# Moving the four-way accumulator sum of the node phase from a Pool and Vector split to Pool alone, with the first chunk summed on Vector

A Trainium2 kernel in raw Bass, reviewed for correctness before it was run.

## The reference

~~~python
import numpy as np
import jax
import jax.numpy as jnp
def _softmax(x, axis=-1):
    return jax.nn.softmax(x, axis=axis)
def _gelu(x):
    return jax.nn.gelu(x, approximate=True)
def _silu(x):
    return jax.nn.silu(x)
def _sigmoid(x):
    return jax.nn.sigmoid(x)
def _layernorm(x, axis=-1, eps=1e-05):
    m = jnp.mean(x, axis=axis, keepdims=True)
    v = jnp.var(x, axis=axis, keepdims=True)
    return (x - m) / jnp.sqrt(v + eps)
def _scatter_add(tgt, idx, src, axis=0):
    return tgt.at[idx].add(src)
def _segment_sum(src, seg, n):
    return jax.ops.segment_sum(src, seg, n)
kernel_name = 'mk_gnn_preln_d2_gnn_r8_74a6dc'
def setup_inputs(seed: int=0):
    np.random.seed(seed)
    _w = jnp.asarray
    def _rec_inputs():
        import jax
        import jax.numpy as jnp
        _gk = jax.random.key(seed)
        x = -0.0003713 + 1 * jax.random.normal(jax.random.fold_in(_gk, 1), (12500, 128), jnp.float32)
        src = jax.random.randint(jax.random.fold_in(_gk, 2), (200000,), 0, 12500, jnp.int32)
        dst = jax.random.randint(jax.random.fold_in(_gk, 3), (200000,), 0, 12500, jnp.int32)
        _o = jnp.argsort(dst, stable=True)
        src = src[_o]
        dst = dst[_o]
        edge_attr_128 = -6.47781e-05 + 0.999943 * jax.random.normal(jax.random.fold_in(_gk, 12), (200000, 128), jnp.float32)
        edge_weight = jax.random.uniform(jax.random.fold_in(_gk, 14), (200000,), jnp.float32, 0.0, 1)
        return (x, src, dst, edge_attr_128, edge_weight)
    x, src, dst, edge_attr_128, edge_weight = _rec_inputs()
    def _L0_gnn_setup():
        import jax, jax.numpy as jnp
        import numpy as np
        LN_EPS = 1e-05
        key = jax.random.key(seed)
        ks = jax.random.split(key, 10)
        N, E, D = (12500, 200000, 128)
        node_feats = jax.random.normal(ks[0], (N, D), dtype=jnp.float32)
        edge_feats = jax.random.normal(ks[1], (E, D), dtype=jnp.float32)
        edge_index = jax.random.randint(ks[2], (2, E), 0, N, dtype=jnp.int64)
        s1 = 1.0 / np.sqrt(D)
        s2 = 1.0 / np.sqrt(2 * D)
        W1 = jax.random.uniform(ks[3], (D, 2 * D), jnp.float32, -s1, s1)
        b1 = jax.random.uniform(ks[4], (2 * D,), jnp.float32, -s1, s1)
        gamma = jnp.ones((2 * D,), jnp.float32)
        beta = jnp.zeros((2 * D,), jnp.float32)
        W2 = jax.random.uniform(ks[5], (2 * D, D), jnp.float32, -s2, s2)
        b2 = jax.random.uniform(ks[6], (D,), jnp.float32, -s2, s2)
        eps = jnp.zeros((1,), jnp.float32)
        return {'node_feats': node_feats, 'edge_feats': edge_feats, 'edge_index': edge_index, 'num_nodes': N, 'eps': eps, 'W1': W1, 'b1': b1, 'gamma': gamma, 'beta': beta, 'W2': W2, 'b2': b2}
    _L0_gnn_all = _L0_gnn_setup()
    _L0_gnn_in = {k: v for k, v in _L0_gnn_all.items() if k in ('eps', 'W1', 'b1', 'gamma', 'beta', 'W2', 'b2')}
    del _L0_gnn_all
    def _L1_gnn_setup():
        import jax, jax.numpy as jnp
        import numpy as np
        N_NODES = 12500
        N_EDGES = 75000
        D_FEAT = 128
        key = jax.random.key(seed)
        k1, k2, k3, k4 = jax.random.split(key, 4)
        features = jax.random.normal(k1, (N_NODES, D_FEAT), dtype=jnp.float32)
        edge_weight = jax.random.uniform(k2, (N_EDGES,), dtype=jnp.float32)
        edge_src = jax.random.randint(k3, (N_EDGES,), 0, N_NODES)
        edge_dst = jax.random.randint(k4, (N_EDGES,), 0, N_NODES)
        return {'features': features, 'edge_weight': edge_weight, 'edge_src': edge_src, 'edge_dst': edge_dst}
    _L1_gnn_all = _L1_gnn_setup()
    _L1_gnn_in = {k: v for k, v in _L1_gnn_all.items() if k in ()}
    del _L1_gnn_all
    return {'x': x, 'src': src, 'dst': dst, 'edge_attr_128': edge_attr_128, 'edge_weight': edge_weight, 'L0_gnn_eps': _L0_gnn_in['eps'], 'L0_gnn_W1': _L0_gnn_in['W1'], 'L0_gnn_b1': _L0_gnn_in['b1'], 'L0_gnn_gamma': _L0_gnn_in['gamma'], 'L0_gnn_beta': _L0_gnn_in['beta'], 'L0_gnn_W2': _L0_gnn_in['W2'], 'L0_gnn_b2': _L0_gnn_in['b2']}
def reference(x, src, dst, edge_attr_128, edge_weight, L0_gnn_eps, L0_gnn_W1, L0_gnn_b1, L0_gnn_gamma, L0_gnn_beta, L0_gnn_W2, L0_gnn_b2):
    import jax
    import jax.numpy as jnp
    def _L0_gnn_ref(node_feats, edge_feats, edge_index, num_nodes, eps, W1, b1, gamma, beta, W2, b2):
        import jax, jax.numpy as jnp
        import numpy as np
        LN_EPS = 1e-05
        message = jax.nn.relu(node_feats[edge_index[1]] + edge_feats)
        message_reduce = jax.ops.segment_sum(message, edge_index[0], num_segments=num_nodes)
        h = (1.0 + eps) * node_feats + message_reduce
        h1 = h @ W1 + b1
        mu = jnp.mean(h1, axis=-1, keepdims=True)
        var = jnp.mean(jnp.square(h1 - mu), axis=-1, keepdims=True)
        h1 = (h1 - mu) * jax.lax.rsqrt(var + LN_EPS) * gamma + beta
        return jax.nn.relu(h1) @ W2 + b2
    def _L1_gnn_ref(features, edge_weight, edge_src, edge_dst):
        import jax, jax.numpy as jnp
        import numpy as np
        N_NODES = 12500
        N_EDGES = 75000
        D_FEAT = 128
        n = features.shape[0]
        msgs = edge_weight[:, None] * features[edge_src]
        agg = jax.ops.segment_sum(msgs, edge_dst, num_segments=n)
        deg = jax.ops.segment_sum(jnp.ones_like(edge_weight), edge_dst, num_segments=n)
        return jnp.where(deg[:, None] > 0, agg, features)
    edge_index = jnp.stack([src, dst])
    h = jnp.maximum(_layernorm(x, axis=-1), 0.0)
    x = x + _L0_gnn_ref(h, edge_attr_128, edge_index, 12500, L0_gnn_eps, L0_gnn_W1, L0_gnn_b1, L0_gnn_gamma, L0_gnn_beta, L0_gnn_W2, L0_gnn_b2)
    h = jnp.maximum(_layernorm(x, axis=-1), 0.0)
    x = x + _L1_gnn_ref(h, edge_weight, src, dst)
    return x
_drawn_inputs = setup_inputs
def setup_inputs(seed=0):
    import zlib
    import numpy as np
    out = dict(_drawn_inputs(seed))
    spreads = {'L0_gnn_gamma': (1.0, 0.2), 'L0_gnn_beta': (0.0, 0.1)}
    factors = {'L0_gnn_b1': 8.0}
    for name, (base, spread) in spreads.items():
        noise = np.random.default_rng([zlib.crc32(name.encode()), seed]).standard_normal(out[name].shape)
        drawn = base * np.exp(spread * noise) if base else spread * noise
        out[name] = jnp.asarray(drawn.astype(out[name].dtype))
    for name, factor in factors.items():
        out[name] = (out[name] * factor).astype(out[name].dtype)
    return out
~~~

## The kernel before

This version passed the check below.

Parts that the change does not touch are left out, as marked.

~~~python
from contextlib import ExitStack
import concourse.bass as bass
from concourse import mybir
P = 128
D = 128
H = 256
TILES = 4
SUPER = P * TILES
SUPERS = 4
GROUP = SUPER * SUPERS
WIN = 64
CHUNK = 7
TURN = -1
MOMENTS = 1
SECOND = CHUNK + 4
MOMENTS2 = SECOND + 1
H2 = MOMENTS2 + CHUNK
SUM_AHEAD = -3
LN_EPS = 1e-5
ALU = mybir.AluOpType
ACT = mybir.ActivationFunctionType
AX_X = mybir.AxisListType.X
F32 = mybir.dt.float32
BF16 = mybir.dt.bfloat16
I32 = mybir.dt.int32
def build(nc, x, src, dst, edge_attr, edge_weight, eps, W1, b1, gamma, beta, W2, b2, out):
    N = x.shape[0]
    E = src.shape[0]
    NJ = -(-N // P)
    NP = NJ * P
    full_parts, rest_nodes = N // NJ, N % NJ
    DUMP = NP
    chunks = NJ // CHUNK
    assert full_parts >= 96 and full_parts < P
    assert NJ % (2 * CHUNK) == 0 and chunks >= 10
    windows = -(-N // WIN)
    G = E // GROUP
    rest = E % GROUP
    assert G >= 2 and rest % TILES == 0 and rest
    tail = [P] * (rest // SUPER) + ([rest % SUPER // TILES] if rest % SUPER else [])
    supers = SUPERS * G + len(tail)
    ROWS = G + 1
    assert ROWS <= P
    widths = [P] * SUPERS
    def view_nodes(t):
        return t.rearrange("(p j) d -> p (j d)", j=NJ)
    def started(value):
        return not isinstance(value, int) or value > 0
    with ExitStack() as ctx:
        def dram(name, shape, dt):
            return nc.dram_tensor(name, shape, dt).ap()
        def sb(name, shape, dt=F32):
            return ctx.enter_context(nc.sbuf_tensor(name, shape, dt))
        def sem(name):
            return ctx.enter_context(nc.semaphore(name))
        h_dram = dram("h_scratch", [NP + WIN, D], F32)
        h2_dram = dram("h2_scratch", [NP, D], F32)
        acc_dram = [dram(f"acc_scratch{t}", [NP + P, D], F32) for t in range(TILES)]
        deg_dram = dram("deg_scratch", [NP], F32)
        X = sb("X", [P, NJ * D])
        src_col = sb("src_col", [P, ROWS * 16])
        rel_col = sb("rel_col", [P, ROWS * 16])
        w_col = sb("w_col", [P, ROWS * 16])
        bases = sb("bases", [1, ROWS * SUPERS], I32)
        ident = sb("ident", [P, P])
        ident_b = sb("ident_b", [P, P], BF16)
        earlier = sb("earlier", [P, P])
        lane = sb("lane", [P, WIN])
# ... lines 69 to 127 left out
        scatter_idx = area(SUPERS * TILES).bitcast(I32).rearrange("p (c t) -> p c t", c=SUPERS)
        accs = area(2 * TILES * CHUNK * D, True).rearrange("p (b r n) -> p b r n", b=2, r=TILES)
        nodes = area(2 * CHUNK * D).rearrange("p (b n) -> p b n", b=2)
        nodesT = area(2 * D).rearrange("p (b d) -> p b d", b=2)
        h1 = area(2 * CHUNK * H).rearrange("p (b j f) -> p b j f", b=2, j=CHUNK)
# ... lines 133 to 144 left out
        base_col = sb("base_col", [P, SUPERS])
        bank = [ctx.enter_context(nc.psum_tensor(f"bank{b}", [P, 512], F32)) for b in range(8)]
        dst_bc, src_bc, gath_ps, sum_ps = bank[0:2], bank[2:4], bank[4:6], bank[6:8]
        nodesT_ps, h1_ps, hnT_ps, mlp_ps = bank[0:2], bank[2:4], bank[4:6], bank[6:8]
        agg_ps, deg_ps = bank[0:2], bank[2:4]
        idx_loaded = sem("idx_loaded")
        idx_zeroed = sem("idx_zeroed")
        const_ready = sem("const_ready")
        weights_loaded = sem("weights_loaded")
        x_zeroed = sem("x_zeroed")
        x_loaded = sem("x_loaded")
        prep = sem("prep")
        REL_MADE, WAY_OUT_MADE, FLAG_MADE, ROWS_MADE, PARTS_MADE = 2, 6, 8, 12, 19
        way_out_turned = sem("way_out_turned")
        flag_spread = sem("flag_spread")
        h_made = sem("h_made")
        eps1_ready = sem("eps1_ready")
        eh_ready = sem("eh_ready")
        sums_added = sem("sums_added")
        pool_turns = sem("pool_turns")
        dve_turns = sem("dve_turns")
        rel_cut = sem("rel_cut")
        flag_ready = sem("flag_ready")
        col_turned = sem("col_turned")
        col_ready = sem("col_ready")
        zeros_ready = sem("zeros_ready")
        cleared = sem("cleared")
        ln_stats = sem("ln_stats")
        ln_mv = sem("ln_mv")
        ln_std = sem("ln_std")
        ln_rstd = sem("ln_rstd")
        ln_nmr = sem("ln_nmr")
        h_stored = [sem(f"h_stored{b}") for b in range(2)]
        eh_stored = [sem(f"eh_stored{b}") for b in range(2)]
        ea_landed = [sem(f"ea_landed{c}") for c in range(SUPERS)]
        hwin_landed = [sem(f"hwin_landed{c}") for c in range(SUPERS)]
        dst_spread = sem("dst_spread")
        src_spread = sem("src_spread")
        onehotT_ready = sem("onehotT_ready")
        h_gathered = sem("h_gathered")
        h_added = sem("h_added")
        message_ready = sem("message_ready")
        same_ready = sem("same_ready")
        before_ready = sem("before_ready")
        dump_ready = sem("dump_ready")
        scatter_idx_ready = sem("scatter_idx_ready")
        merged = sem("merged")
        summed_ready = sem("summed_ready")
        scattered = [sem(f"scattered{t}") for t in range(TILES)]
        accs_landed = [sem(f"accs_landed{b}") for b in range(2)]
        pool_summed = sem("pool_summed")
        nodes_ready = sem("nodes_ready")
        nodes_turned = sem("nodes_turned")
        nodesT_ready = sem("nodesT_ready")
        h1_done = sem("h1_done")
        h1_ready = sem("h1_ready")
        mlp_stats = sem("mlp_stats")
        mlp_mv = sem("mlp_mv")
        mlp_std = sem("mlp_std")
        mlp_rstd = sem("mlp_rstd")
        mlp_nmr = sem("mlp_nmr")
        hn_ready = sem("hn_ready")
        hn_turned = sem("hn_turned")
        reluT_ready = sem("reluT_ready")
        mlp_done = sem("mlp_done")
        b2_added = sem("b2_added")
        x1_ready = sem("x1_ready")
        ln2_stats = sem("ln2_stats")
        ln2_mv = sem("ln2_mv")
        ln2_std = sem("ln2_std")
        ln2_rstd = sem("ln2_rstd")
        ln2_nmr = sem("ln2_nmr")
        h2_ready = sem("h2_ready")
        h2_stored = [sem(f"h2_stored{b}") for b in range(2)]
        agg_zeroed = sem("agg_zeroed")
        deg_zeroed = sem("deg_zeroed")
        gather_idx_ready = sem("gather_idx_ready")
        gathered_landed = [sem(f"gathered_landed{c}") for c in range(SUPERS)]
        weighted = sem("weighted")
        rel_shifted = sem("rel_shifted")
        onehot_ready = sem("onehot_ready")
        agg_done = sem("agg_done")
        agg_added = sem("agg_added")
        deg_stored = sem("deg_stored")
        deg_loaded = sem("deg_loaded")
        no_edge_ready = sem("no_edge_ready")
        h2_loaded = [sem(f"h2_loaded{b}") for b in range(4)]
        agg_copied = sem("agg_copied")
        agg_turned = sem("agg_turned")
        agg_out = sem("agg_out")
        own_ready = sem("own_ready")
        result_ready = sem("result_ready")
        stored = sem("stored")
        CONSTS = 11
        CLEARS = TILES + 2 + (TILES - 2) * chunks
        WEIGHTS = 7
        def part_cuts(n):
            cut = n // 16 * 16
            return [(a, b) for a, b in ((0, cut), (cut, n)) if b > a]
        node_cuts = [(a, b, NJ) for a, b in part_cuts(full_parts)]
        if rest_nodes:
# ... lines 246 to 263 left out
        def over_turns(turn):
# ... lines 265 to 276 left out
            return run
        def lagging(turn, lag):
            m, b, t = turn
            chunk, j = divmod(t - lag, CHUNK)
# ... lines 281 to 283 left out
            return [(m + pair, b, j)]
        def number(m, b, j=0):
            return CHUNK * (2 * m + b) + j, (CHUNK * b + j) % 2
        def over_windows(eng, nw, step):
# ... lines 288 to 296 left out
        def _(sp):
# ... lines 298 to 370 left out
            def load_accs(m, b):
                q = 2 * m + b
                if started(q - 1):
                    sp.wait_ge(nodes_ready, q - 1)
                for t in range(TILES):
                    sp.dma_start(accs[:, b, t, :], view_nodes(acc_dram[t][0:NP, :])[
                        :, bass.ds(q * CHUNK * D, CHUNK * D)]).then_inc(accs_landed[b], 16)
            def store_h2(m, b):
                q = 2 * m + b
# ... lines 380 to 419 left out
            sp.wait_ge(stored, 16 * (len(part_cuts(full_parts)) * chunks // 2 + (rest_nodes > 0)))
        @block.gpsimd
        def _(pool):
            for rows in (dst_i, src_i, w_rows):
                nc.gpsimd.memset(rows, 0).then_inc(idx_zeroed, 1)
            nc.gpsimd.memset(zeros, 0.0).then_inc(zeros_ready, 1)
            nc.gpsimd.memset(ident[:, :], 0.0).then_inc(const_ready, 1)
            nc.gpsimd.memset(earlier[:, :], 1.0).then_inc(const_ready, 1)
            nc.gpsimd.memset(ones[:, :], 1.0).then_inc(const_ready, 1)
            nc.gpsimd.memset(ln_eps[:, :], LN_EPS).then_inc(const_ready, 1)
            nc.gpsimd.iota(lane[:, :], pattern=[[1, WIN]], base=0, channel_multiplier=0,
                           allow_small_or_imprecise_dtypes=True).then_inc(const_ready, 1)
            nc.gpsimd.iota(win_node[:, :], pattern=[[WIN, windows]], base=0, channel_multiplier=1,
                           allow_small_or_imprecise_dtypes=True).then_inc(const_ready, 1)
            nc.gpsimd.iota(win_first[:, :], pattern=[[WIN, windows]], base=0, channel_multiplier=0,
                           allow_small_or_imprecise_dtypes=True).then_inc(const_ready, 1)
            nc.gpsimd.iota(dump_col[:, :], pattern=[[0, 1]], base=DUMP, channel_multiplier=1,
                           allow_small_or_imprecise_dtypes=True).then_inc(const_ready, 1)
            pool.wait_ge(const_ready, 8)
            nc.gpsimd.affine_select(out=ident[:, :], in_=ident[:, :], compare_op=ALU.not_equal, fill=1.0,
                                    base=0, pattern=[[-1, P]], channel_multiplier=1).then_inc(const_ready, 1)
            nc.gpsimd.affine_select(out=earlier[:, :], in_=earlier[:, :], compare_op=ALU.is_ge, fill=0.0,
                                    base=-1, pattern=[[-1, P]], channel_multiplier=1).then_inc(const_ready, 1)
            pool.wait_ge(const_ready, 10)
            nc.gpsimd.tensor_copy(ident_b[:, :], ident[:, :]).then_inc(const_ready, 1)
            pool.wait_ge(prep, REL_MADE)
            nc.gpsimd.affine_select(out=rel_f, in_=rel_f, compare_op=ALU.is_ge, fill=0.0, base=E - 1,
                                    pattern=[[-1, GROUP]], channel_multiplier=-GROUP).then_inc(rel_cut, 1)
            pool.wait_ge(weights_loaded, 16 * WEIGHTS)
            def add_b2(m):
                for b in range(2):
                    q = 2 * m + b
                    pool.wait_ge(h_made, q + 1)
                    at = bass.ds(q * CHUNK * D, CHUNK * D)
                    nc.gpsimd.tensor_tensor(
                        X[:, at].rearrange("p (j d) -> p j d", d=D), X[:, at].rearrange("p (j d) -> p j d", d=D),
                        b2_bc[:, :].rearrange("p (a d) -> p a d", a=1).to_broadcast([P, CHUNK, D]),
                        ALU.add).then_inc(b2_added, 1)
            over_chunks(pool, add_b2)
            pool.wait_ge(cleared, 16 * CLEARS)
            for b in range(2):
                pool.wait_ge(eh_stored[b], 16 * (chunks // 2))
            def scatter(k, parts):
                for c, n in enumerate(parts):
                    i = SUPERS * k + c
                    pool.wait_ge(scatter_idx_ready, i + 1)
                    pool.wait_ge(summed_ready, i + 1)
                    for t in range(TILES):
                        if started(i):
                            pool.wait_ge(scattered[t], 16 * i)
                        pool.sem_inc(pool_turns, 1)
                        nc.gpsimd.indirect_dma_start(
                            acc_dram[t], bass.IndirectOffsetOnAxis(scatter_idx[0:n, c, t:t + 1], 0),
                            summed[0:n, c % 2, t, :], None, compute_op=ALU.add).then_inc(scattered[t], 16)
            over_groups(pool, scatter)
            def sum_three(m, b):
                q = 2 * m + b
                pool.wait_ge(accs_landed[b], 16 * TILES * (m + 1))
                nc.gpsimd.tensor_tensor(accs[:, b, 2, :], accs[:, b, 2, :], accs[:, b, 3, :], ALU.add).then_inc(
                    pool_summed, 1)
                pool.wait_ge(pool_summed, 2 * q + 1)
                nc.gpsimd.tensor_tensor(accs[:, b, 1, :], accs[:, b, 1, :], accs[:, b, 2, :], ALU.add).then_inc(
                    pool_summed, 1)
            def norm(m, b):
                pool.wait_ge(mlp_nmr, 2 * m + b + 1)
                pool.sem_inc(pool_turns, 1)
                for j in range(CHUNK):
                    nc.gpsimd.tensor_scalar(h1[:, b, j, :], h1[:, b, j, :], rstd[:, b, j:j + 1],
                                            nmr[:, b, j:j + 1], ALU.mult, ALU.add).then_inc(hn_ready, 1)
            sum_three(0, 0)
            sum_three(0, 1)
            sum_three(1, 0)
            with pool.Fori(0, chunks // 2 - 2) as m:
                norm(m, 0)
                sum_three(m + 1, 1)
                norm(m, 1)
                sum_three(m + 2, 0)
            norm(chunks // 2 - 2, 0)
            sum_three(chunks // 2 - 1, 1)
            norm(chunks // 2 - 2, 1)
            for b in range(2):
                norm(chunks // 2 - 1, b)
            for b in range(2):
                pool.wait_ge(h2_stored[b], 16 * (chunks // 2))
            def gathers(nw):
                def group(k, parts):
                    for c, n in enumerate(parts):
                        i = SUPERS * k + c
                        pool.wait_ge(gather_idx_ready, i + 1)
                        if started(i - SUPERS + 1):
                            pool.wait_ge(agg_done, (i - SUPERS + 1) * nw)
                        pool.sem_inc(pool_turns, 1)
                        for t in range(TILES):
                            nc.gpsimd.indirect_dma_start(
                                gathered[0:n, c, t, :], None, h2_dram,
                                bass.IndirectOffsetOnAxis(gather_idx[0:n, c, t:t + 1], 0)).then_inc(gathered_landed[c], 16)
                over_groups(pool, group)
            both_ways(pool, gathers)
            pool.wait_ge(no_edge_ready, 1)
            def own(f, places):
                for b in range(places):
                    q = 4 * f + b
                    pool.wait_ge(h2_loaded[b], 16 * (f + 1))
                    nc.gpsimd.tensor_tensor(
                        h2_in[:, b, :, :], h2_in[:, b, :, :],
                        no_edge[:, bass.ds(q * CHUNK, CHUNK)].rearrange("p (j a) -> p j a", a=1).to_broadcast(
                            [P, CHUNK, D]), ALU.mult).then_inc(own_ready, 1)
            own(0, 4)
            with pool.Fori(1, chunks // 4) as f:
                own(f, 4)
            if chunks % 4:
                own(chunks // 4, chunks % 4)
        @block.tensor
        def _(pe):
            pe.wait_ge(const_ready, CONSTS)
            pe.wait_ge(prep, WAY_OUT_MADE)
            nc.tensor.transpose(bank[0][0:1, 0:P], spread[:, 3:4], ident[:, :]).then_inc(way_out_turned, 1)
            pe.wait_ge(prep, FLAG_MADE)
            nc.tensor.matmul(bank[1][:, 0:1], ones[0:1, :], flag_f[:, :], start=True, stop=True).then_inc(
                flag_spread, 1)
            pe.wait_ge(prep, ROWS_MADE)
            n = 0
            for rows in (src_f, rel_f, w_rows):
                for c in range(SUPERS):
                    if n >= 2:
                        pe.wait_ge(col_ready, n - 1)
                    for t in range(TILES):
                        last = nc.tensor.transpose(bank[2 + n % 2][:, t * P:(t + 1) * P],
                                                   rows[:, c * SUPER + t:(c + 1) * SUPER:TILES], ident[:, :])
# ... lines 549 to 612 left out
            def turn_nodes(m, b, j):
                n, s = number(m, b, j)
                if j == 0:
                    pe.wait_ge(nodes_ready, 2 * m + b + 1)
                if started(n - 1):
                    pe.wait_ge(nodesT_ready, n - 1)
                nc.tensor.transpose(nodesT_ps[s][:, 0:P], nodes[:, b, j * D:(j + 1) * D],
                                    ident[:, :]).then_inc(nodes_turned, 1)
            def first_product(m, b, j):
                n, s = number(m, b, j)
                pe.wait_ge(nodesT_ready, n + 1)
                if started(n - 1):
# ... lines 625 to 627 left out
            def turn_hn(m, b, j):
                n, s = number(m, b, j)
                pe.wait_ge(hn_ready, n + 1)
                if started(n - 1):
# ... lines 632 to 636 left out
            def second_product(m, b, j):
                n, s = number(m, b, j)
                pe.wait_ge(reluT_ready, 2 * (n + 1))
                if started(n - 1):
# ... lines 641 to 645 left out
            def turn(*at):
                for node in lagging(at, TURN):
                    turn_nodes(*node)
                for node in lagging(at, SECOND - 1):
                    turn_hn(*node)
                for node in lagging(at, 0):
                    first_product(*node)
                for node in lagging(at, SECOND):
                    second_product(*node)
            turn_nodes(0, 0, 0)
# ... lines 656 to 691 left out
        def _(act):
# ... lines 693 to 739 left out
            def turned_nodes(m, b, j):
                n, s = number(m, b, j)
                act.wait_ge(nodes_turned, n + 1)
                if started(n - 1):
                    act.wait_ge(h1_done, n - 1)
                nc.scalar.copy(nodesT[:, s, :], nodesT_ps[s][:, 0:P]).then_inc(nodesT_ready, 1)
            def turned_hn(m, b, j):
                n, s = number(m, b, j)
                act.wait_ge(hn_turned, n + 1)
                if started(n - 1):
# ... lines 750 to 754 left out
            def first_std(m, b):
                act.wait_ge(mlp_mv, number(m, b)[0] + CHUNK)
                nc.scalar.activation(std[:, b, :], mv[:, b, :, 1], ACT.Sqrt, bias=ln_eps[:, 0:1]).then_inc(
                    mlp_std, 1)
            def second_std(m, b):
                act.wait_ge(ln2_mv, number(m, b)[0] + CHUNK)
                nc.scalar.activation(std2[:, :], mv2[:, :, 1], ACT.Sqrt, bias=ln_eps[:, 0:1]).then_inc(ln2_std, 1)
            def make_h2(m, b, j):
                n, _ = number(m, b, j)
                if j == 0:
                    act.wait_ge(ln2_nmr, 2 * m + b + 1)
# ... lines 766 to 770 left out
            def turn(*at):
                for node in lagging(at, TURN):
                    turned_nodes(*node)
                for node in lagging(at, SECOND - 1):
                    turned_hn(*node)
                for m, b, j in lagging(at, MOMENTS):
                    if j == CHUNK - 1:
                        first_std(m, b)
                for m, b, j in lagging(at, MOMENTS2):
                    if j == CHUNK - 1:
                        second_std(m, b)
                for node in lagging(at, H2):
                    make_h2(*node)
            half = aggT_words // 2
# ... lines 785 to 819 left out
        def _(dve):
# ... lines 821 to 836 left out
            prep_step(nc.vector.tensor_reduce(spread[:, 1:2], rel_f, AX_X, ALU.min))
            prep_step(nc.vector.tensor_scalar(spread[:, 2:3], spread[:, 0:1], float(1 - WIN), None, ALU.add))
            prep_step(nc.vector.scalar_tensor_tensor(out=spread[:, 3:4], in0=spread[:, 1:2], scalar=-1.0,
                                                     in1=spread[:, 2:3], op0=ALU.mult, op1=ALU.max))
# ... lines 841 to 863 left out
            dve.wait_ge(weights_loaded, 16 * WEIGHTS)
            nc.vector.tensor_scalar(eps_col[:, :], eps_col[:, :], 1.0, None, ALU.add).then_inc(eps1_ready, 1)
            dve.wait_ge(x_loaded, 16 * len(node_cuts))
            def norm_x(m):
# ... lines 868 to 896 left out
            def messages(nw):
# ... lines 898 to 901 left out
                def merge_plan(c, n, i):
                    b = c % 2
                    dve.wait_ge(src_spread, i + 1)
                    if started(i - 1):
                        dve.wait_ge(merged, i - 1)
                    nc.vector.tensor_tensor(
                        same[0:n, b, :, 0:n],
                        src_bc[b][0:n, 0:n * TILES].rearrange("p (e t) -> p t e", t=TILES),
                        src_col[0:n, cols(i)].rearrange("p (t a) -> p t a", a=1).to_broadcast([n, TILES, n]),
                        ALU.is_equal).then_inc(same_ready, 1)
                    dve.wait_ge(same_ready, i + 1)
                    for t in range(TILES):
                        nc.vector.tensor_tensor_reduce(
                            out=masked[0:n, b, t, 0:n], in0=same[0:n, b, t, 0:n], in1=earlier[0:n, 0:n], scale=1.0,
                            scalar=0.0, op0=ALU.mult, op1=ALU.add,
                            accum_out=before[0:n, b, t:t + 1]).then_inc(before_ready, 1)
                    dve.wait_ge(before_ready, TILES * (i + 1))
                    nc.vector.tensor_scalar(dump_or_0[0:n, b, :], before[0:n, b, :], 1.0, dump_col[0:n, 0:1],
                                            ALU.min, ALU.mult).then_inc(dump_ready, 1)
                    dve.wait_ge(dump_ready, i + 1)
                    if started(i - 1):
                        dve.wait_ge(summed_ready, i - 1)
                    nc.vector.tensor_tensor(scatter_idx[0:n, c, :], dump_or_0[0:n, b, :], src_col[0:n, cols(i)],
                                            ALU.max).then_inc(scatter_idx_ready, 1)
                def add_h(c, n, k, i, step):
                    dve.wait_ge(ea_landed[c], 16 * (k + 1))
                    dve.wait_ge(h_gathered, step + 1)
                    if nw > 1 and started(step):
                        dve.wait_ge(h_added, step)
                    nc.vector.tensor_tensor(ea[0:n, c, :, :], ea[0:n, c, :, :], gath_ps[c % 2][0:n, :].rearrange(
                        "p (t d) -> p t d", t=TILES), ALU.add).then_inc(h_added, 1)
                def group(k, parts):
                    for c, n in enumerate(parts):
                        i = SUPERS * k + c
                        dve.wait_ge(dst_spread, i + 1)
                        if nw == 1:
                            one_hot(c, n, i, i, 0)
                            merge_plan(c, n, i)
                            add_h(c, n, k, i, i)
                        else:
                            merge_plan(c, n, i)
                            with dve.Fori(0, nw) as w:
                                one_hot(c, n, i, i * nw + w, w)
                                add_h(c, n, k, i, i * nw + w)
                over_groups(dve, group)
            both_ways(dve, messages)
            for t in range(TILES):
                dve.wait_ge(scattered[t], 16 * supers)
            dve.wait_ge(b2_added, chunks)
            nc.vector.memset(aggT[:, 0:aggT_words // 2], 0.0).then_inc(agg_zeroed, 1)
            def sum_all(m, b):
                dve.wait_ge(pool_summed, 2 * (2 * m + b + 1))
                if started(2 * m + b - 1):
                    dve.wait_ge(nodes_turned, number(m, b)[0] - CHUNK)
                nc.vector.tensor_tensor(nodes[:, b, :], accs[:, b, 0, :], accs[:, b, 1, :], ALU.add).then_inc(
                    nodes_ready, 1)
            def first_product(m, b, j):
                n, s = number(m, b, j)
                dve.wait_ge(h1_done, n + 1)
                if started(n - 2 * CHUNK + 1):
                    dve.wait_ge(hn_turned, n - 2 * CHUNK + 1)
                nc.vector.tensor_tensor(h1[:, b, j, :], h1_ps[s][:, 0:H], b1_bc[:, :], ALU.add).then_inc(h1_ready, 1)
            def first_stats(m, b, j):
                dve.wait_ge(h1_ready, number(m, b, j)[0] + 1)
                nc.vector.bn_stats(stats[:, b, j, :], h1[:, b, j, :]).then_inc(mlp_stats, 1)
            def first_moments(m, b):
                dve.wait_ge(mlp_stats, number(m, b)[0] + CHUNK)
                dve.sem_inc(dve_turns, 1)
                for j in range(CHUNK):
                    nc.vector.bn_aggr(mv[:, b, j, :], stats[:, b, j, :]).then_inc(mlp_mv, 1)
            def first_norm(m, b):
                q = 2 * m + b
                dve.wait_ge(mlp_std, q + 1)
                nc.vector.reciprocal(rstd[:, b, :], std[:, b, :]).then_inc(mlp_rstd, 1)
                dve.wait_ge(mlp_rstd, q + 1)
                nc.vector.scalar_tensor_tensor(out=nmr[:, b, :], in0=mv[:, b, :, 0], scalar=-1.0,
                                               in1=rstd[:, b, :], op0=ALU.mult, op1=ALU.mult).then_inc(mlp_nmr, 1)
            def second_product(m, b, j):
                n, s = number(m, b, j)
                own = X[:, bass.ds(n * D, D)]
                dve.wait_ge(mlp_done, n + 1)
                nc.vector.tensor_tensor(own, own, mlp_ps[s][:, 0:D], ALU.add).then_inc(x1_ready, 1)
            def second_stats(m, b, j):
                n, _ = number(m, b, j)
                dve.wait_ge(x1_ready, n + 1)
                dve.sem_inc(dve_turns, 1)
                nc.vector.bn_stats(stats2[:, j, :], X[:, bass.ds(n * D, D)]).then_inc(ln2_stats, 1)
            def second_moments(m, b):
                dve.wait_ge(ln2_stats, number(m, b)[0] + CHUNK)
                dve.sem_inc(dve_turns, 1)
                for j in range(CHUNK):
                    nc.vector.bn_aggr(mv2[:, j, :], stats2[:, j, :]).then_inc(ln2_mv, 1)
            def second_norm(m, b):
                q = 2 * m + b
                dve.wait_ge(ln2_std, q + 1)
                if started(q - 1):
                    dve.wait_ge(h2_ready, number(m, b)[0] - CHUNK)
                nc.vector.reciprocal(rstd2[:, b, :], std2[:, :]).then_inc(ln2_rstd, 1)
                dve.wait_ge(ln2_rstd, q + 1)
                nc.vector.scalar_tensor_tensor(out=nmr2[:, b, :], in0=mv2[:, :, 0], scalar=-1.0,
                                               in1=rstd2[:, b, :], op0=ALU.mult, op1=ALU.mult).then_inc(ln2_nmr, 1)
            def turn(*at):
                first_whole = [(m, b) for m, b, j in lagging(at, MOMENTS) if j == CHUNK - 1]
                second_whole = [(m, b) for m, b, j in lagging(at, MOMENTS2) if j == CHUNK - 1]
                for chunk in first_whole:
                    first_moments(*chunk)
                for chunk in second_whole:
                    second_moments(*chunk)
                for node in lagging(at, 0):
                    first_product(*node)
                for node in lagging(at, SECOND):
                    second_product(*node)
                for chunk in first_whole:
                    first_norm(*chunk)
                for node in lagging(at, 0):
                    first_stats(*node)
                for node in lagging(at, SECOND):
                    second_stats(*node)
                for chunk in second_whole:
                    second_norm(*chunk)
                for m, b, j in lagging(at, SUM_AHEAD):
                    if j == 0:
                        sum_all(m, b)
            sum_all(0, 0)
            over_turns(turn)(dve)
            for b in range(2):
                dve.wait_ge(h2_stored[b], 16 * (chunks // 2))
            dve.wait_ge(agg_zeroed, 2)
            dve.wait_ge(deg_zeroed, 1)
            def one_hot(b, n, rel):
                nc.vector.tensor_tensor(
                    onehot[0:n, b, :, :],
                    lane[0:n, :].rearrange("p (a v) -> p a v", a=1).to_broadcast([n, TILES, WIN]),
                    rel.rearrange("p (t a) -> p t a", a=1).to_broadcast([n, TILES, WIN]),
                    ALU.is_equal).then_inc(onehot_ready, 1)
            def add_sums(b, step, base):
                at = bass.ds(base, WIN)
                dve.wait_ge(agg_done, step + 1)
                if started(step):
                    dve.wait_ge(sums_added, 2 * step)
                nc.vector.tensor_tensor(aggT[:, at], aggT[:, at], agg_ps[b][:, 0:WIN], ALU.add).then_inc(
                    sums_added, 1)
                nc.vector.tensor_tensor(deg[:, at], deg[:, at], deg_ps[b][0:1, 0:WIN], ALU.add).then_inc(
                    sums_added, 1)
            def sums(nw):
                def group(k, parts):
                    for c, n in enumerate(parts):
                        i = SUPERS * k + c
                        if nw == 1:
                            if started(i - 1):
                                dve.wait_ge(agg_done, i - 1)
                            one_hot(c % 2, n, rel_col[0:n, cols(i)])
                            if started(i):
                                add_sums((c - 1) % 2, i - 1, dve.value_load(
                                    bases[0:1, bass.ds(i - 1, 1)], min_val=0, max_val=N - 1))
                        else:
                            with dve.Fori(0, nw) as w:
                                nc.vector.tensor_scalar(rel_win[0:n, :], rel_col[0:n, cols(i)],
                                                        win_first[0:n, bass.ds(w, 1)], None,
                                                        ALU.subtract).then_inc(rel_shifted, 1)
                                dve.wait_ge(rel_shifted, i * nw + w + 1)
                                one_hot(c % 2, n, rel_win[0:n, :])
                                add_sums(c % 2, i * nw + w, w * WIN)
                over_groups(dve, group)
                if nw == 1:
                    last = supers - 1
                    add_sums((len(tail) - 1) % 2, last, dve.value_load(
                        bases[0:1, last:last + 1], min_val=0, max_val=N - 1))
                dve.wait_ge(sums_added, 2 * supers * nw)
            both_ways(dve, sums)
            dve.sem_inc(agg_added, 1)
            dve.wait_ge(deg_loaded, 16)
            nc.vector.tensor_scalar(no_edge[:, :], deg_nodes[:, :], 0.0, None, ALU.is_equal).then_inc(no_edge_ready, 1)
            dve.wait_ge(no_edge_ready, 1)
            def results(f, places):
                for pair in range(0, places, 2):
                    for b in (pair, pair + 1):
                        q = 4 * f + b
                        dve.wait_ge(agg_turned, q + 1)
                        for j0, j1 in ((0, 4), (4, CHUNK)):
                            own = X[:, bass.ds((q * CHUNK + j0) * D, (j1 - j0) * D)]
                            nc.vector.tensor_tensor(own, own, bank[4 + 2 * (b % 2) + j0 // 4][:, 0:(j1 - j0) * D],
                                                    ALU.add).then_inc(agg_out, 1)
                    for b in (pair, pair + 1):
                        q = 4 * f + b
# ... lines 1087 to 1089 left out
                        nc.vector.tensor_tensor(own, own, h2_in[:, b, :, :].rearrange("p j d -> p (j d)"),
                                                ALU.add).then_inc(result_ready, 1)
            results(0, 4)
            with dve.Fori(1, chunks // 4) as f:
# ... lines 1094 to 1096 left out
_INS = ["x", "src", "dst", "edge_attr_128", "edge_weight", "L0_gnn_eps", "L0_gnn_W1", "L0_gnn_b1",
        "L0_gnn_gamma", "L0_gnn_beta", "L0_gnn_W2", "L0_gnn_b2"]
def kernel(**inputs):
# ... lines 1100 to 1105 left out
    for name in _INS:
        a = _np.ascontiguousarray(inputs[name])
        arrays[f"in_{name}"] = a
        args.append(nc.dram_tensor(f"in_{name}", a.shape, _mybir.dt.from_np(a.dtype), kind="ExternalInput").ap())
    shape = arrays["in_x"].shape
    args.append(nc.dram_tensor("out_0", shape, _mybir.dt.float32, kind="ExternalOutput").ap())
# ... lines 1112 to 1115 left out
~~~

## The change

The node phase adds four scatter accumulators per chunk into `nodes`. Until now Pool added three of them and Vector added the fourth inside its turn loop, at `SUM_AHEAD`. The new version gives the whole sum to Pool as two pair sums and a final add, which takes work and a cross-engine handoff out of Vector's loop. Only chunk 0 is summed on Vector, by `sum_first`, so that both engines fill the pipeline side by side while Pool starts at chunk 1.

~~~diff
--- before.py
+++ after.py
@@ -14,9 +14,8 @@
 MOMENTS = 1
 SECOND = CHUNK + 4
 MOMENTS2 = SECOND + 1
 H2 = MOMENTS2 + CHUNK
-SUM_AHEAD = -3
 LN_EPS = 1e-5
 ALU = mybir.AluOpType
 ACT = mybir.ActivationFunctionType
 AX_X = mybir.AxisListType.X
@@ -191,9 +190,10 @@
         merged = sem("merged")
         summed_ready = sem("summed_ready")
         scattered = [sem(f"scattered{t}") for t in range(TILES)]
         accs_landed = [sem(f"accs_landed{b}") for b in range(2)]
-        pool_summed = sem("pool_summed")
+        pair_summed = sem("pair_summed")
+        first_summed = sem("first_summed")
         nodes_ready = sem("nodes_ready")
         nodes_turned = sem("nodes_turned")
         nodesT_ready = sem("nodesT_ready")
         h1_done = sem("h1_done")
@@ -471,32 +471,34 @@
                         nc.gpsimd.indirect_dma_start(
                             acc_dram[t], bass.IndirectOffsetOnAxis(scatter_idx[0:n, c, t:t + 1], 0),
                             summed[0:n, c % 2, t, :], None, compute_op=ALU.add).then_inc(scattered[t], 16)
             over_groups(pool, scatter)
-            def sum_three(m, b):
+            def sum_all(m, b):
                 q = 2 * m + b
                 pool.wait_ge(accs_landed[b], 16 * TILES * (m + 1))
-                nc.gpsimd.tensor_tensor(accs[:, b, 2, :], accs[:, b, 2, :], accs[:, b, 3, :], ALU.add).then_inc(
-                    pool_summed, 1)
-                pool.wait_ge(pool_summed, 2 * q + 1)
-                nc.gpsimd.tensor_tensor(accs[:, b, 1, :], accs[:, b, 1, :], accs[:, b, 2, :], ALU.add).then_inc(
-                    pool_summed, 1)
+                for t in (0, 2):
+                    nc.gpsimd.tensor_tensor(accs[:, b, t, :], accs[:, b, t, :], accs[:, b, t + 1, :],
+                                            ALU.add).then_inc(pair_summed, 1)
+                pool.wait_ge(pair_summed, 2 * q)
+                if started(q - 1):
+                    pool.wait_ge(nodes_turned, number(m, b)[0] - CHUNK)
+                nc.gpsimd.tensor_tensor(nodes[:, b, :], accs[:, b, 0, :], accs[:, b, 2, :], ALU.add).then_inc(
+                    nodes_ready, 1)
             def norm(m, b):
                 pool.wait_ge(mlp_nmr, 2 * m + b + 1)
                 pool.sem_inc(pool_turns, 1)
                 for j in range(CHUNK):
                     nc.gpsimd.tensor_scalar(h1[:, b, j, :], h1[:, b, j, :], rstd[:, b, j:j + 1],
                                             nmr[:, b, j:j + 1], ALU.mult, ALU.add).then_inc(hn_ready, 1)
-            sum_three(0, 0)
-            sum_three(0, 1)
-            sum_three(1, 0)
+            sum_all(0, 1)
+            sum_all(1, 0)
             with pool.Fori(0, chunks // 2 - 2) as m:
                 norm(m, 0)
-                sum_three(m + 1, 1)
+                sum_all(m + 1, 1)
                 norm(m, 1)
-                sum_three(m + 2, 0)
+                sum_all(m + 2, 0)
             norm(chunks // 2 - 2, 0)
-            sum_three(chunks // 2 - 1, 1)
+            sum_all(chunks // 2 - 1, 1)
             norm(chunks // 2 - 2, 1)
             for b in range(2):
                 norm(chunks // 2 - 1, b)
             for b in range(2):
@@ -948,13 +950,15 @@
             for t in range(TILES):
                 dve.wait_ge(scattered[t], 16 * supers)
             dve.wait_ge(b2_added, chunks)
             nc.vector.memset(aggT[:, 0:aggT_words // 2], 0.0).then_inc(agg_zeroed, 1)
-            def sum_all(m, b):
-                dve.wait_ge(pool_summed, 2 * (2 * m + b + 1))
-                if started(2 * m + b - 1):
-                    dve.wait_ge(nodes_turned, number(m, b)[0] - CHUNK)
-                nc.vector.tensor_tensor(nodes[:, b, :], accs[:, b, 0, :], accs[:, b, 1, :], ALU.add).then_inc(
+            def sum_first():
+                dve.wait_ge(accs_landed[0], 16 * TILES)
+                for t in (0, 2):
+                    nc.vector.tensor_tensor(accs[:, 0, t, :], accs[:, 0, t, :], accs[:, 0, t + 1, :],
+                                            ALU.add).then_inc(first_summed, 1)
+                dve.wait_ge(first_summed, 2)
+                nc.vector.tensor_tensor(nodes[:, 0, :], accs[:, 0, 0, :], accs[:, 0, 2, :], ALU.add).then_inc(
                     nodes_ready, 1)
             def first_product(m, b, j):
                 n, s = number(m, b, j)
                 dve.wait_ge(h1_done, n + 1)
@@ -1018,12 +1022,9 @@
                 for node in lagging(at, SECOND):
                     second_stats(*node)
                 for chunk in second_whole:
                     second_norm(*chunk)
-                for m, b, j in lagging(at, SUM_AHEAD):
-                    if j == 0:
-                        sum_all(m, b)
-            sum_all(0, 0)
+            sum_first()
             over_turns(turn)(dve)
             for b in range(2):
                 dve.wait_ge(h2_stored[b], 16 * (chunks // 2))
             dve.wait_ge(agg_zeroed, 2)
~~~

## The check

The check is the build for the chip, then a run in the instruction-level simulator with its race detector on. The run must end, and the outputs must be finite and agree with the reference within bounds. The ways it can end:

A. it passes
B. a data race: two accesses to the same memory (SBUF, PSUM or DRAM) that nothing orders, a PSUM bank conflict among them
C. a semaphore race: a wait that different increments can meet, or an increment or clear that is not ordered with a wait and can change what the wait sees
D. deadlock or hang: instructions wait on each other for ever, whether the build finds the cycle, the simulator stops, or the run times out
E. NaN or inf turns up in an output or on the way
F. wrong values: finite, but they differ from the reference by more than the check allows
G. a read of memory that was never written or still holds another tile's data, or an access out of bounds
H. the build refuses the kernel: no space, an operand or instruction that the hardware rules do not allow, or a check of the builder such as low-precision accumulation
I. the chip stops the program with an error

## The review, before the run

The sizes are N = 12500, NJ = 98 and `chunks` = 14. Chunk q = 2m + b uses half b of `accs` and `nodes`.

**`nodes_ready`, the highest risk.** It used to have one producer, Vector's `sum_all`, in chunk order. Now Vector increments it once for q = 0 in `sum_first`, and Pool increments it for q = 1 to 13. The consumers still read the value as "chunks 0 to value-1 are summed":
- PE: `pe.wait_ge(nodes_ready, 2 * m + b + 1)`, which is 1 for chunk 0.
- SP: `sp.wait_ge(nodes_ready, q - 1)`, which is 1 before chunk 2 is loaded over `accs[:, 0]`.

What could order Pool's first increment after Vector's?
- Pool's `sum_all(0, 1)` waits for `accs_landed[1]` at 64 and for its own `pair_summed` at 2.
- Its `nodes_turned` wait is skipped, because `started(q - 1)` is `started(0)`, which is false.
- SP's `load_accs(0, 1)` also skips its `nodes_ready` wait, for the same reason.
- `sum_first` waits for `accs_landed[0]` and `first_summed`, and nothing in it concerns Pool.

The two increments are therefore unordered, and either can make the value 1. If Pool's lands first, PE transposes `nodes[:, 0, :]` before Vector has written it. SP may also load chunk 2 over `accs[:, 0]` while Vector is still summing it.

By likely timing Vector wins: chunk 0 is probably loaded first, and Pool's two-input adds are about twice as slow (the Trainium skill, "GPSIMD Engine Reference"). The values may then come out right, but timing is not an order, and a race detector should object to the wait for 1. The new sums got separate semaphores per engine (`pair_summed`, `first_summed`), but `nodes_ready` did not.

**Later values of `nodes_ready`.** Pool's q = 2 waits for `nodes_turned` at 14 - 7 = 7, so it follows PE's pass over chunk 0. From there Pool is the only producer and the order holds. A wait for 2 needs both first increments, so it would be sound. Only the value 1 is ambiguous.

**`accs_landed[0]`.** Vector's wait for 64 precedes chunk 2's increments only through SP's `nodes_ready` wait for 1. It inherits the same weakness.

**`pair_summed`.** Pool starts at q = 1 and adds two per chunk, so after chunk q the count is 2q. This matches `pool.wait_ge(pair_summed, 2 * q)`. The final add reads pieces 0 and 2 after that wait. `first_summed` reaches 2 before Vector's last add. Both are safe.

**Coverage.** The calls give q = 1 and 2, then 2m+3 and 2m+4 for m = 0 to 4 (3 to 12), then 13. With `sum_first` that makes 14 chunks, each summed once.

**Reuse of `nodes`.** Chunk q overwrites chunk q-2, and the wait 7q - 7 = 7(q-1) covers every transpose of chunk q-2. Safe.

**Deadlock.** Pool's sum of q waits for PE to turn node 7q-8, at PE turn 7q-9. That turn needs normalised rows only up to chunk q-3, and Pool's `norm` of q-3 comes before the sum of q. For q = 3, `nodes_turned` reaches 14 at turn 12, which needs hn rows 0 to 2 from `norm(0, 0)`, already issued. The chain closes.

**Overlay memory.** `nodes` may reuse edge-phase bytes. Pool reaches it through `accs_landed`, whose loads must follow the finished scatters, as they did for `accs` before. The omitted SP lines are unchanged. Safe as far as shown.

**Operands and numerics.** All adds are fp32, SBUF to SBUF, of equal shape [128, 896]. Only the association of the four terms changes. No PSUM is involved on Pool. Removing `SUM_AHEAD` is harmless unless an omitted line uses it.

**Least trusted place:** the shared increment of `nodes_ready` by `sum_first` and by Pool's `sum_all(0, 1)`.

A 13%, B 11%, C 69%, D 2%, E 1%, F 1%, G 1%, H 1%, I 1%.

Forecast: C.

## The result

The version failed with a semaphore race.

~~~text
SemaphoreRace: Pool (I-1206) increments semaphore 158:nodes_ready from 1 to 2 and is not ordered after SP (I-661)'s wait for it >= 1, which can be met by DVE (I-6322) (incremented it to 1) and also by this update: on hardware the wait may pass after either.
~~~

## The repair

A later version passed the same check. Against the failing version:

~~~diff
--- before.py
+++ after.py
@@ -483,18 +483,19 @@
                     pool.wait_ge(nodes_turned, number(m, b)[0] - CHUNK)
                 nc.gpsimd.tensor_tensor(nodes[:, b, :], accs[:, b, 0, :], accs[:, b, 2, :], ALU.add).then_inc(
                     nodes_ready, 1)
             def norm(m, b):
                 pool.wait_ge(mlp_nmr, 2 * m + b + 1)
                 pool.sem_inc(pool_turns, 1)
                 for j in range(CHUNK):
                     nc.gpsimd.tensor_scalar(h1[:, b, j, :], h1[:, b, j, :], rstd[:, b, j:j + 1],
                                             nmr[:, b, j:j + 1], ALU.mult, ALU.add).then_inc(hn_ready, 1)
+            pool.wait_ge(nodes_ready, 1)
             sum_all(0, 1)
             sum_all(1, 0)
             with pool.Fori(0, chunks // 2 - 2) as m:
                 norm(m, 0)
                 sum_all(m + 1, 1)
                 norm(m, 1)
                 sum_all(m + 2, 0)
             norm(chunks // 2 - 2, 0)
             sum_all(chunks // 2 - 1, 1)
~~~

## Why

**The fault.** The change gives `nodes_ready` two producers. Vector increments it once, at the end of `sum_first`, for chunk 0. Pool increments it for chunks 1 to 13, at the end of its new `sum_all`. Before the change every increment came from Vector's `sum_all` in program order, so a value of 1 could only mean that chunk 0 was summed.

The waits still read it that way. SP runs `sp.wait_ge(nodes_ready, q - 1)` in `load_accs`, which asks for 1 at q = 2, before the load that overwrites `accs[:, 0]`. PE runs `pe.wait_ge(nodes_ready, 2 * m + b + 1)`, which asks for 1 before it turns chunk 0.

**Nothing orders the first two increments.** Pool's first call is `sum_all(0, 1)`, with q = 1:
- It waits for `accs_landed[1]` to reach 64.
- It waits for `pair_summed` to reach 2, which Pool's own two adds supply.
- It skips the `nodes_turned` wait, because `started(q - 1)` is `started(0)`, which is false.
- The loads of chunk 1 skip SP's `nodes_ready` wait for the same reason.

On the other side `sum_first` waits for `accs_landed[0]` and for `first_summed`, which only Vector increments. So Vector's increment for chunk 0 and Pool's for chunk 1 may come in either order.

**The message.** In the simulated run Vector came first (DVE "incremented it to 1") and Pool then took the value "from 1 to 2". SP's wait for >= 1 could be met after Vector's increment. Pool's update was ordered neither after that wait nor after Vector's increment. With the order reversed, Pool's update alone would meet the wait, which is what "on hardware the wait may pass after either" says.

The printed SP wait that yields 1 is the one in `load_accs` at q = 2. Some SP lines are left out, so tying I-661 to it is an inference.

**The repair.** It adds one line, `pool.wait_ge(nodes_ready, 1)`, before `sum_all(0, 1)`; every other line in its diff is context. Pool follows its own program order, so none of its increments can precede this wait, and only Vector's increment can meet it. The value 1 again means that `sum_first` has finished. Pool's update to 2 still need not follow SP's wait, but it can no longer stand in for Vector's increment. The version with this line passed.

This is a cure and not only a silencing. PE cannot turn `nodes[:, 0, :]` before Vector has written it. SP cannot load chunk 2 over `accs[:, 0]` before Vector's last add has read it. From q = 2 on, the existing `nodes_turned` wait, 7 at q = 2, puts Pool's final add behind PE's pass over chunk 0, which follows PE's wait for 1.

The split into `pair_summed` and `first_summed` has no part in the fault: each has one producer and one waiter, on the same engine. The repair leaves both as they were.

**Cost and alternative.** Pool's pair sums of chunk 1 now also wait for Vector's chunk 0. A wait placed only before Pool's final add for q = 1 should give the same order with less delay (not run).

**Not settled.** The message names only SP's wait; whether PE's wait for 1 would have been reported next is not shown. Nor is it shown that any run produced wrong values.

## On a chip

It could do harm on a chip: if Pool's increment landed first, PE would transpose chunk 0 before Vector had written it, and SP could load chunk 2 over `accs[:, 0]` while Vector was still reading it, giving wrong results. This rests on the code and on the Trainium skill's page "Trainium Architecture — The Big Picture", which says that engines run in parallel and synchronise only through semaphores; no run on a chip is shown, and in the simulated order Vector came first.

## The review in hindsight

The review was right in both cause and letter. The deciding step was to list the producers of `nodes_ready` and ask "What could order Pool's first increment after Vector's?". It then closed each candidate with a line: `accs_landed[1]`, Pool's own `pair_summed`, the `nodes_turned` wait skipped because `started(0)` is false, and SP's skipped wait for the loads of chunk 1. It also worked out that SP's `q - 1` gives 1 before chunk 2, which fits the wait the tool named, and that only the value 1 is ambiguous.

One supporting remark was thin. "By likely timing Vector wins" rests on a guess at the load order and on the speed of the adds, but leaves out the `aggT` memset that stands ahead of `sum_first` in Vector's code, so the margin was not worked out. The run did show Vector first. The review did not let this guess decide, since it added that "timing is not an order".

## What to carry to other kernels

When work moves from one engine to two, list every semaphore that both now increment and ask, for each value waited for, which increments can produce it. A count that says "items up to n are done" cannot be trusted at a value that an increment for a later item can help to reach, and producers whose increments are not ordered among themselves can make that possible. Look hardest at the first trips, where guards such as `started(q - 1)` skip the waits that order the later ones. Making the second producer wait for the first one's count was enough here.
